# A change to a kernel

A Trainium2 kernel in Tile for eight cores. Each change is traced through the code before it is run; then its result is given, and at the end why.

## The inputs

From the reference program:

~~~python
kernel_name = 'mk_recurrent_d1_jaxref_r4_7b965c'
~~~

The reference program's inputs, by name, type and shape, before any split over the cores:

~~~text
L0_attn_x: bfloat16 [4, 1024, 256]
L0_attn_time_mix_k: bfloat16 [256]
L0_attn_time_mix_v: bfloat16 [256]
L0_attn_time_mix_r: bfloat16 [256]
L0_attn_time_decay: bfloat16 [256]
L0_attn_time_first: bfloat16 [256]
L0_attn_Wk: bfloat16 [256, 256]
L0_attn_Wv: bfloat16 [256, 256]
L0_attn_Wr: bfloat16 [256, 256]
L0_attn_Wo: bfloat16 [256, 256]
L0_attn_ln_w: bfloat16 [256]
L0_attn_ln_b: bfloat16 [256]
L0_ffn_router_weight: bfloat16 [8, 256]
L0_ffn_correction_bias: bfloat16 [8]
L0_ffn_w_gate: bfloat16 [8, 256, 128]
L0_ffn_w_up: bfloat16 [8, 256, 128]
L0_ffn_w_down: bfloat16 [8, 128, 256]
L0_ffn_sw_gate: bfloat16 [256, 128]
L0_ffn_sw_up: bfloat16 [256, 128]
L0_ffn_sw_down: bfloat16 [128, 256]
~~~

## The kernel

This version passes the check below.

~~~python
import contextlib
import concourse.bass as bass
from concourse import mybir
from concourse.libnrt import PhysicalAddress, get_dma_mask_from_physical, logical_to_physical_core_id
from concourse.masks import make_identity
F32 = mybir.dt.float32
BF = mybir.dt.bfloat16
ALU = mybir.AluOpType
AF = mybir.ActivationFunctionType
AX = mybir.AxisListType
ET = mybir.EngineType
EPS = 1e-5
def input_shard_spec():
    return {"L0_attn_x": (("core_a", "core_b"), "hbm", None)}
def route(arm, rank, src=None):
    base = arm.logical - arm.logical % 8
    phys = lambda r: logical_to_physical_core_id(base + r, arm.node_id_4, trn_type="TRN2")
    pd = phys(rank)
    pa = PhysicalAddress.from_phys(pd, node_id=arm.node_id_4)
    mask = get_dma_mask_from_physical(int(arm) % 128 if src is None else phys(src), pd)
    return dict(pid=pa.pnc, routing_id=pa.rid, dma_engine_mask=mask)
def arrivals(arm, rank, srcs):
    return sum(bin(route(arm, rank, r)["dma_engine_mask"]).count("1") for r in srcs)
def kernel(tc, ins, outs):
    nc = tc.nc
    with contextlib.ExitStack() as st:
        body(tc, nc, ins, outs[0], st)
def body(tc, nc, ins, out, st):
    V, S, P, T, Y = nc.vector, nc.scalar, nc.gpsimd, nc.tensor, nc.sync
    x = ins["L0_attn_x"][:, :, :].flatten_outer_dims()
    cp = st.enter_context(tc.sbuf_pool(name="const", bufs=1))
    wk = st.enter_context(tc.sbuf_pool(name="work", bufs=8))
    pt = st.enter_context(tc.psum_pool(name="pt", bufs=2))
    pm = st.enter_context(tc.psum_pool(name="pm", bufs=4))
    pf = st.enter_context(tc.psum_pool(name="pf", bufs=2))
    dp = st.enter_context(tc.tile_pool(name="dram", bufs=1, space=bass.MemoryType.DRAM))
    st.enter_context(tc.manual_schedule(engines={ET.PE, ET.Activation, ET.DVE, ET.Pool, ET.SP}))
    def sb(shape, name, dt=F32):
        return cp.tile(shape, dt, name=name)
    stp = [sb([128, 1], f"stp{d}") for d in range(2)]
    hal = sb([128, 2], "hal", BF)
    rec = sb([128, 8, 4, 256], "rec", BF)
    P.memset(hal[:], 0.0)
    wn = [sb([128, 2, 256], f"wn{i}", BF) for i in range(4)]
    vec = sb([128, 7, 2], "vec", BF)
    rwn = sb([8, 256], "rwn", BF)
    xt = [sb([128, 2, 256], f"xt{h}", BF) for h in range(2)]
    xj = lambda j: xt[j // 2][:, j % 2, :]
    cb = sb([128, 8], "cb", BF)
    sg, su = sb([128, 2, 128], "sg", BF), sb([128, 2, 128], "su", BF)
    wg, wu = sb([128, 8, 2, 128], "wg", BF), sb([128, 8, 2, 128], "wu", BF)
    sd, wd = sb([128, 256], "sd", BF), sb([128, 8, 256], "wd", BF)
    def ldw(i, nm, q=Y):
        q.dma_start(out=wn[i][:], in_=ins["L0_attn_" + nm][:, :].rearrange("(p k) c -> p k c", k=2))
    def ldv(i, nm, q=Y):
        q.dma_start(out=vec[:, i, :], in_=ins["L0_attn_" + nm][:].rearrange("(p k) -> p k", k=2))
    for j in range(4):
        Y.dma_start(out=xj(j), in_=x[128 * j:128 * j + 128, :])
    Y.dma_start(out=rwn[:], in_=ins["L0_ffn_router_weight"][:, :])
    ldw(0, "Wk")
    ldv(0, "time_mix_k")
    ldv(1, "ln_w")
    ldv(2, "ln_b")
    ldw(2, "Wr")
    Y.dma_start(out=cb[:], in_=ins["L0_ffn_correction_bias"][:].unsqueeze(0).broadcast_to([128, 8]))
    ldv(3, "time_mix_r")
    def ldgu(w, nm, lo, hi):
        Y.dma_start(out=w[:, lo:hi], in_=ins["L0_ffn_" + nm][lo:hi, :, :].rearrange("e (p k) i -> p e k i", k=2))
    ldgu(wg, "w_gate", 0, 8)
    ldgu(wu, "w_up", 0, 4)
    Y.dma_start(out=sg[:], in_=ins["L0_ffn_sw_gate"][:, :].rearrange("(p k) i -> p k i", k=2))
    Y.dma_start(out=su[:], in_=ins["L0_ffn_sw_up"][:, :].rearrange("(p k) i -> p k i", k=2))
    junk = sb([128, 512], "junk", BF)
    V.memset(junk[:], 0.0)
    e0 = sb([128, 4, 9], "e0")
    V.memset(e0[:, :, 8:9], 1e-20)
    ident = sb([128, 128], "ident", BF)
    make_identity(nc, ident[:])
    ones = sb([128, 128], "ones", BF)
    P.memset(ones[:], 1.0)
    mhalf = sb([128, 4], "mhalf")
    P.memset(mhalf[:], -0.5)
    ldv(4, "time_mix_v", P)
    ldv(5, "time_decay", P)
    ldv(6, "time_first", P)
    ldw(1, "Wv", P)
    ldw(3, "Wo", P)
    cc = st.enter_context(tc.collective(replica_groups=[list(range(8))], shared_outs=[stp[0][:], stp[1][:], hal[:], rec[:]], sems=8))
    even = nc.vector.partition_id() % 2 == 0
    dmy = sb([128, 1], "dmy")
    S.activation(dmy[:], junk[:, 0:1], AF.Sqrt)
    warm = pm.tile([128, 512], F32, name="mm")
    def heat(n):
        for _ in range(n):
            T.matmul(warm[:], junk[:, 0:128], junk[:], start=True, stop=True)
    vf = sb([128, 2, 2], "vf")
    mxk = sb([128, 2, 2], "mxk")
    mxr = sb([128, 2], "mxr")
    mxv = sb([128, 2], "mxv")
    wk_ = sb([128, 2, 2, 256], "wk", BF)
    wv = sb([128, 2, 256], "wv", BF)
    wr = sb([128, 2, 256], "wr", BF)
    wo = sb([128, 2, 256], "wo", BF)
    def wT(i, ps):
        for k in range(2):
            for r in range(2):
                T.transpose(ps[:, k, r * 128:(r + 1) * 128], wn[i][:, r, k::2], ident[:])
    def wev(k, w):
        S.activation(wk_[:, w, k, :], wps[:, k, :], AF.Identity, scale=mxk[:, w, k:k + 1])
    bst = sb([128, 4, 6], "bst")
    mv = sb([128, 4, 2], "mv")
    va = sb([128, 4], "va")
    rs = sb([128, 2, 4], "rs")
    xn = sb([128, 4, 256], "xn", BF)
    xr = sb([128, 4, 256], "xr", BF)
    xT = sb([128, 2, 512], "xT", BF)
    rwT = sb([128, 2, 8], "rwT", BF)
    heat(5)
    rps = pf.tile([128, 2, 8], BF, name="ffn")
    xps_ = []
    for h in range(2):
        xps = pt.tile([128, 2, 256], BF, name="tp")
        for j in range(2):
            for k in range(2):
                T.transpose(xps[:, k, j * 128:(j + 1) * 128], xj(2 * h + j)[:, k::2], ident[:])
        xps_.append(xps)
    S.copy(xT[:, :, 0:256], xps_[0][:])
    for k in range(2):
        T.transpose(rps[:, k, :], rwn[:, k::2], ident[0:8, 0:8])
    heat(1)
    rs1, rs2 = rs[:, 0, :], rs[:, 1, :]
    def xr_(j, eng=V):
        eng.tensor_scalar(xr[:, j, :], xj(j), mv[:, j, 0:1], rs2[:, j:j + 1], ALU.subtract, ALU.mult)
    def xn_(j):
        V.tensor_scalar(xn[:, j, :], xj(j), mv[:, j, 0:1], rs1[:, j:j + 1], ALU.subtract, ALU.mult)
    def var2(hs):
        V.tensor_scalar(va[:, hs], mv[:, hs, 1], 1.0 + EPS, EPS * EPS, ALU.mult, ALU.add)
        S.activation(va[:, hs], va[:, hs], AF.Sqrt)
    lo, hi2 = slice(0, 2), slice(2, 4)
    V.bn_stats(bst[:, 0, :], xj(0))
    V.bn_stats(bst[:, 1, :], xj(1))
    V.bn_aggr(mv[:, 0, :], bst[:, 0, :])
    V.bn_stats(bst[:, 2, :], xj(2))
    V.bn_aggr(mv[:, 1, :], bst[:, 1, :])
    V.bn_stats(bst[:, 3, :], xj(3))
    var2(lo)
    S.copy(xT[:, :, 256:512], xps_[1][:])
    V.bn_aggr(mv[:, 2, :], bst[:, 2, :])
    V.tensor_copy(rwT[:], rps[:])
    V.bn_aggr(mv[:, 3, :], bst[:, 3, :])
    V.reciprocal(rs2[:, lo], va[:, lo])
    var2(hi2)
    S.activation(dmy[:], junk[:, 0:1], AF.Silu)
    xr_(0)
    xr_(1)
    V.reciprocal(rs2[:, hi2], va[:, hi2])
    V.tensor_copy(mxk[:, 0, :], vec[:, 0, :])
    V.tensor_scalar(mxk[:, 1, :], vec[:, 0, :], -1.0, 1.0, ALU.mult, ALU.add)
    xr_(2)
    xr_(3)
    P.tensor_copy(vf[:], vec[:, 1:3, :])
    P.tensor_scalar(rs1[:], mv[:, :, 1], EPS, None, ALU.add)
    P.tensor_tensor(rs1[:], rs1[:], mhalf[:], ALU.pow)
    lg = pf.tile([128, 5, 8], F32, name="ffn")
    wkv = pt.tile([128, 4, 256], BF, name="tp")
    wps, vps = wkv[:, 0:2, :], wkv[:, 2:4, :]
    wT(0, wps)
    for k in range(2):
        T.matmul(lg[:, 4, :], ones[:], rwT[:, k, :], start=(k == 0), stop=(k == 1))
    for j in range(4):
        for k in range(2):
            T.matmul(lg[:, j, :], xT[:, k, j * 128:(j + 1) * 128], rwT[:, k, :], start=(k == 0), stop=(k == 1))
    wT(1, vps)
    rws, l1, sc, sfc = sb([128, 8], "rws"), sb([128, 4, 8], "l1"), sb([128, 4, 8], "sc"), sb([128, 4, 8], "sfc")
    l1r = sb([128, 4, 8], "l1r")
    bc_e = lambda ap: ap.unsqueeze(2).broadcast_to([128, 4, 8])
    bc_j = lambda ap: ap.unsqueeze(1).broadcast_to([128, 4, 8])
    V.tensor_scalar(wk_[:, 0, 0, :], wps[:, 0, :], mxk[:, 0, 0:1], None, ALU.mult)
    wev(0, 1)
    V.tensor_copy(rws[:], lg[:, 4, :])
    hc = sb([128, 2], "hc", BF)
    aT = sb([128, 2, 512], "aT", BF)
    nT = [sb([128, 512], f"nT{k}", BF) for k in range(2)]
    arp = [pm.tile([128, 512], BF, name="mm") for k in range(2)]
    wro = pt.tile([128, 4, 256], BF, name="tp")
    rps_r, ops = wro[:, 0:2, :], wro[:, 2:4, :]
    for j in range(4):
        for k in range(2):
            T.transpose(arp[k][:, j * 128:(j + 1) * 128], xr[:, j, k::2], ident[:])
    for j in range(4):
        T.transpose(ops[:, j // 2, j % 2 * 128:(j % 2 + 1) * 128], wn[3][:, j % 2, j // 2::2], ident[:])
    wT(2, rps_r)
    for k in range(2):
        V.tensor_scalar(aT[:, k, :], arp[k][:], vf[:, 0, k:k + 1], vf[:, 1, k:k + 1], ALU.mult, ALU.add)
    wev(1, 0)
    wev(1, 1)
    S.copy(wv[:], vps)
    V.tensor_tensor(l1[:], bc_j(rws[:]), bc_e(mv[:, :, 0]), ALU.mult)
    V.tensor_copy(hc[:], aT[:, :, 511])
    xn_(0)
    V.tensor_tensor(l1[:], lg[:, 0:4, :], l1[:], ALU.subtract)
    xn_(1)
    V.scalar_tensor_tensor(l1[:], l1[:], 1e-20, bc_e(rs1), ALU.add, ALU.mult)
    S.activation(sc[:], l1[:], AF.Silu)
    decay, first = sb([128, 2], "decay"), sb([128, 2], "first")
    tv, sl, sln = sb([128, 2, 2], "tv"), sb([128, 2, 2], "sl"), sb([128, 2, 2], "sln")
    xn_(2)
    xn_(3)
    V.reciprocal(l1r[:], l1[:])
    S.copy(wr[:], rps_r)
    df = [sb([128, 512], f"df{k}", BF) for k in range(2)]
    dfs = [sb([128, 512], f"dfs{k}", BF) for k in range(2)]
    xv_ = [sb([128, 512], f"xv{k}", BF) for k in range(2)]
    xq = [sb([128, 512], f"xq{k}", BF) for k in range(2)]
    dfr = [sb([128, 512], f"dfr{k}", BF) for k in range(2)]
    def diff(k):
        P.tensor_tensor(df[k][:, 1:512], aT[:, k, 1:512], aT[:, k, 0:511], ALU.subtract)
    diff(0)
    for arm in tc.SwitchCoreId([ET.Pool], n=512):
        r = arm.logical % 8
        if r % 2 == 0:
            cc.remote_dma(hal[:], hc[:], remote_sem=cc.sems[0], local_sem=cc.sems[7], **route(arm, r + 1))
        else:
            cc.wait_inc(cc.sems[0], arrivals(arm, r, [r - 1]), acquire=[hal[:]])
    P.tensor_copy(mxv[:], vec[:, 4, :])
    P.memset(wu[0:1, 4, 0, 0:1], 0.0)
    ldgu(wu, "w_up", 4, 8)
    diff(1)
    for k in range(2):
        P.tensor_tensor(df[k][:, 0:1], aT[:, k, 0:1], hal[:, k:k + 1], ALU.subtract)
    P.memset(wd[0:1, 0, 0:1], 0.0)
    Y.dma_start(out=wd[:], in_=ins["L0_ffn_w_down"][:, :, :].rearrange("e i h -> i e h"))
    Y.dma_start(out=sd[:], in_=ins["L0_ffn_sw_down"][:, :])
    P.tensor_scalar(dfs[1][:], df[1][:], mxv[:, 1:2], None, ALU.mult)
    Kp = [pm.tile([128, 512], F32, name="mm") for d in range(2)]
    def kmain(k, d):
        dd = slice(d * 128, (d + 1) * 128)
        T.matmul(Kp[d][:], wk_[:, 0, k, dd], aT[:, k, :], start=(k == 0), stop=False, skip_group_check=True)
        T.matmul(Kp[d][:, 1:512], wk_[:, 1, k, dd], aT[:, k, 0:511], start=False, stop=False, skip_group_check=True)
    kmain(0, 0)
    kmain(0, 1)
    kmain(1, 0)
    kmain(1, 1)
    nps = [pf.tile([128, 512], BF, name="ffn") for k in range(2)]
    for k in range(2):
        for j in range(4):
            T.transpose(nps[k][:, j * 128:(j + 1) * 128], xn[:, j, k::2], ident[:])
    for d in range(2):
        for k in range(2):
            T.matmul(Kp[d][:, 0:1], wk_[:, 1, k, d * 128:(d + 1) * 128], hal[:, k:k + 1], start=False, stop=(k == 1), skip_group_check=True)
    hhs = {}
    def gu(j, u, mid=None, evac=None):
        tsl = slice(j * 128, (j + 1) * 128)
        es = [8] if u == 2 else range(4 * u, 4 * u + 4)
        n = len(es)
        gp = pm.tile([128, 4, 128], F32, name="mm")
        up = pm.tile([128, 4, 128], F32, name="mm") if u < 2 else gp[:, 1:2, :]
        for dst, w, ws in ((gp, wg, sg), (up, wu, su)):
            if mid is not None and dst is up:
                mid()
            for q, e in enumerate(es):
                for k in range(2):
                    lw = ws[:, k, :] if e == 8 else w[:, e, k, :]
                    T.matmul(dst[:, q, :], lw, nT[k][:, tsl], start=(k == 0), stop=(k == 1))
        a = wk.tile([128, 4, 128], BF, name="a")
        hh = wk.tile([128, 4, 128], BF, name="hh" if u < 2 else "hs")
        hhs[j, u] = hh
        us = wk.tile([128, 4, 128], BF, name="us") if evac is not None else up
        return (lambda: S.activation(a[:, 0:n, :], gp[:, 0:n, :], AF.Silu), lambda: S.copy(us[:, 0:n, :], up[:, 0:n, :]),
                lambda: (evac or V).tensor_tensor(hh[:, 0:n, :], a[:, 0:n, :], us[:, 0:n, :], ALU.mult))
    def cmul(j, u, eng):
        hcb = wk.tile([128, 4, 128], BF, name="hcb")
        eng.tensor_tensor(hcb[:], hhs[j, u][:], cB[:, j, 4 * u:4 * u + 4, :], ALU.mult)
        hhs[j, u] = hcb
    ffns = {}
    def down(j):
        ffns[j] = pf.tile([128, 256], F32, name="ffn")
        for e in [8] + list(range(8)):
            hh = hhs[j, 2] if e == 8 else hhs[j, e // 4]
            T.matmul(ffns[j][:], hh[:, 0 if e == 8 else e % 4, :], sd[:] if e == 8 else wd[:, e, :], start=e == 8, stop=e == 7)
    Kb = sb([128, 2, 512], "Kb", BF)
    Rb, RV = sb([128, 2, 512], "Rb", BF), sb([128, 2, 512], "RV", BF)
    SS, zz = sb([128, 2, 512], "SS", BF), sb([128, 2, 512], "zz", BF)
    hi, sm = sb([128, 8, 2], "hi"), sb([128, 8, 2], "sm")
    gs, g2, gm = sb([128, 8], "gs"), sb([128, 8], "g2"), sb([128, 4, 2], "gm")
    mk, m8, mr = sb([128, 4, 8], "mk"), sb([128, 4, 8], "m8"), sb([128, 4, 8], "mr")
    dn, comb = sb([128, 4], "dn"), sb([128, 4, 8], "comb", BF)
    V.tensor_tensor(sc[:], sc[:], l1r[:], ALU.mult)
    V.tensor_copy(mxr[:], vec[:, 3, :])
    V.tensor_tensor(sfc[:], sc[:], bc_j(cb[:]), ALU.add)
    s4 = sfc[:].rearrange("p j (g q t) -> p (j g) q t", g=2, q=2)
    V.tensor_scalar(tv[:], vec[:, 5:7, :], 1e-20, None, ALU.add)
    V.tensor_copy(nT[1][:], nps[1][:])
    V.tensor_tensor(hi[:], s4[:, :, :, 0], s4[:, :, :, 1], ALU.max)
    V.tensor_tensor(sm[:], s4[:, :, :, 0], s4[:, :, :, 1], ALU.add)
    S.copy(nT[0][:], nps[0][:])
    for d in range(2):
        S.copy(Kb[:, d, :], Kp[d][:])
    S.activation(sl[:], tv[:], AF.Silu)
    S.activation(sln[:], tv[:], AF.Silu, scale=-1.0)
    def xmix(dst, d, k):
        P.tensor_tensor(dst[k][:, 1:512], d[k][:, 1:512], aT[:, k, 0:511], ALU.add)
        P.tensor_tensor(dst[k][:, 0:1], d[k][:, 0:1], hal[:, k:k + 1], ALU.add)
    xmix(xv_, dfs, 1)
    V.tensor_tensor(gs[:], hi[:, :, 0], hi[:, :, 1], ALU.add)
    V.tensor_tensor(g2[:], sm[:, :, 0], sm[:, :, 1], ALU.max)
    V.tensor_tensor(gs[:], gs[:], g2[:], ALU.max)
    gsv = gs[:].rearrange("p (j g) -> p j g", g=2)
    V.tensor_tensor(gm[:, :, 0], gsv[:, :, 0], gsv[:, :, 1], ALU.is_ge)
    V.tensor_tensor(gm[:, :, 1], gsv[:, :, 0], gsv[:, :, 1], ALU.is_lt)
    V.tensor_tensor(mk[:].rearrange("p j (g q) -> p (j g) q", g=2), sfc[:].rearrange("p j (g q) -> p (j g) q", g=2),
                    gm[:].rearrange("p j g -> p (j g)").unsqueeze(2).broadcast_to([128, 8, 4]), ALU.mult)
    for j in range(4):
        V.max(m8[:, j, :], mk[:, j, :])
    V.memset(m8[:, :, 2:8], 1e30)
    V.reciprocal(decay[:], tv[:, 0, :])
    V.reciprocal(first[:], sln[:, 1, :])
    for j in range(4):
        V.match_replace(out=mr[:, j, :], in_to_replace=m8[:, j, :], in_values=mk[:, j, :], imm_value=-1e30)
    V.tensor_tensor(decay[:], sl[:, 0, :], decay[:], ALU.mult)
    V.scalar_tensor_tensor(first[:], sl[:, 1, :], -1.0, first[:], ALU.mult, ALU.mult)
    V.scalar_tensor_tensor(e0[:, :, 0:8], mr[:], -1e30, sc[:], ALU.is_equal, ALU.mult)
    V.tensor_reduce(dn[:], e0[:], AX.X, ALU.add)
    V.reciprocal(dn[:], dn[:])
    V.tensor_tensor(comb[:], e0[:, :, 0:8], bc_e(dn[:]), ALU.mult)
    def rdiff(k):
        S.activation(dfr[k][:], df[k][:], AF.Identity, scale=mxr[:, k:k + 1])
    a00, us00, hh00 = gu(0, 0, None, V)
    a00()
    us00()
    cps = pt.tile([8, 512], BF, name="tp")
    cT = sb([8, 512], "cT", BF)
    a01, us01, hh01 = gu(0, 1, None, V)
    a01()
    S.activation(dfs[0][:], df[0][:], AF.Identity, scale=mxv[:, 0:1])
    xmix(xv_, dfs, 0)
    us01()
    a02, us02, hh02 = gu(0, 2, None, V)
    a02()
    us02()
    a10, _, hh10 = gu(1, 0)
    for j in range(4):
        T.transpose(cps[:, j * 128:(j + 1) * 128], comb[:, j, :], ident[:])
    S.copy(cT[:], cps[:])
    a10()
    cd = dp.tile([4, 8, 128], BF, name="cd")
    Y.dma_start(out=cd[:].rearrange("j e t -> e j t"), in_=cT[:].rearrange("e (j t) -> e j t", j=4))
    cB = sb([128, 4, 8, 128], "cB", BF)
    for j in range(4):
        Y.dma_start(out=cB[:, j, :, :], in_=cd[j:j + 1, :, :].broadcast_to([128, 8, 128]))
    se = [sb([128, 1], f"se{d}") for d in range(2)]
    def scan(d, init, lo=0, hi=512):
        V.tensor_tensor_scan(SS[:, d, lo:hi], decay[:, d:d + 1].broadcast_to([128, hi - lo]), Kb[:, d, lo:hi], init, ALU.mult, ALU.add)
    def pass_state(d, half):
        for arm in tc.SwitchCoreId([ET.Pool], n=512):
            r = arm.logical % 8
            if r % 2 == 0:
                if half == 0:
                    cc.remote_dma(stp[d][:], se[d][:], remote_sem=cc.sems[1 + d], local_sem=cc.sems[7], **route(arm, r + 1))
            elif half == 1:
                cc.wait_inc(cc.sems[1 + d], arrivals(arm, r, [r - 1]), acquire=[stp[d][:]])
    with tc.If(even):
        scan(0, 0.0)
        V.tensor_copy(se[0][:], SS[:, 0, 511:512])
    pass_state(0, 0)
    hh02()
    hh00()
    P.tensor_scalar(dfr[0][:], df[0][:], mxr[:, 0:1], None, ALU.mult)
    pass_state(0, 1)
    with tc.If(even):
        scan(1, 0.0)
        V.tensor_copy(se[1][:], SS[:, 1, 511:512])
    pass_state(1, 0)
    hh10()
    hh01()
    with tc.If(even == 0):
        scan(0, stp[0][:])
    xmix(xq, dfr, 0)
    rdiff(1)
    a11, _, hh11 = gu(1, 1)
    a11()
    hh11()
    pass_state(1, 1)
    xmix(xq, dfr, 1)
    Vp = [pf.tile([128, 512], F32, name="ffn") for d in range(2)]
    for k in (1, 0):
        for d, ps in enumerate(Vp):
            T.matmul(ps[:], wv[:, k, d * 128:(d + 1) * 128], xv_[k][:], start=(k == 1), stop=(k == 0))
    for d in range(2):
        S.copy(RV[:, d, :], Vp[d][:])
    a12, us12, hh12 = gu(1, 2, None, V)
    a12()
    us12()
    hh12()
    with tc.If(even == 0):
        scan(1, stp[1][:])
    a20, _, hh20 = gu(2, 0)
    a20()
    hh20()
    def first_S(d):
        S.activation(zz[:, d, :], SS[:, d, :], AF.Identity, scale=first[:, d:d + 1])
    first_S(0)
    a21, _, hh21 = gu(2, 1)
    a21()
    first_S(1)
    Rp = [pm.tile([128, 512], F32, name="mm") for d in range(2)]
    for k in range(2):
        for d, ps in enumerate(Rp):
            T.matmul(ps[:], wr[:, k, d * 128:(d + 1) * 128], xq[k][:], start=(k == 0), stop=(k == 1))
    for d in range(2):
        S.activation(Rb[:, d, :], Rp[d][:], AF.Tanh, scale=0.5)
    cmul(0, 0, P)
    cmul(0, 1, V)
    cmul(1, 0, P)
    V.tensor_tensor(zz[:], zz[:], Kb[:], ALU.add)
    hh21()
    V.tensor_tensor(zz[:], zz[:], RV[:], ALU.mult)
    a22, _, hh22 = gu(2, 2)
    a22()
    hh22()
    cmul(1, 1, P)
    for d in range(2):
        V.scalar_tensor_tensor(zz[:, d, :], Rb[:, d, :], 1.0, zz[:, d, :], ALU.add, ALU.mult)
    S.activation(wo[:].rearrange("d r (p k) -> d r k p", k=2), ops.rearrange("d r (k p) -> d r k p", k=2), AF.Identity, scale=0.5)
    ss = {}
    def ypsum(j):
        y = pt.tile([128, 256], F32, name="tp")
        for d in range(2):
            T.matmul(y[:], zz[:, d, j * 128:(j + 1) * 128], wo[:, d, :], start=(d == 0), stop=(d == 1))
        return y
    def yadd(j, y):
        ss[j] = wk.tile([128, 256], BF, name="s")
        V.tensor_tensor(ss[j][:], y[:], xn[:, j, :], ALU.add)
    def ymat(j):
        yadd(j, ypsum(j))
    gs_ = {}
    def down_g(j):
        down(j)
        gs_[j] = wk.tile([128, 256], BF, name="g")
        S.activation(gs_[j][:], ffns[j][:], AF.Silu)
    def fin(j):
        V.tensor_tensor(ss[j][:], ss[j][:], gs_[j][:], ALU.mult)
        V.tensor_tensor(rec[:, 0, j, :], ss[j][:], xj(j), ALU.add)
    def send(j, cs=slice(0, 256), n=1):
        for arm in tc.SwitchCoreId([ET.Pool], n=512):
            r = arm.logical % 8
            if r:
                cc.remote_dma(rec[:, r, j, cs], rec[:, 0, j, cs], remote_sem=cc.sems[3 + j], local_sem=cc.sems[7], **route(arm, 0))
            elif n:
                cc.wait_inc(cc.sems[3 + j], n * arrivals(arm, 0, range(1, 8)), acquire=[rec[:, 1:8, j, :]])
    ov = out[:, :, :].flatten_outer_dims().rearrange("(r j p) c -> p r j c", r=8, j=4)
    pid_s = nc.sync.partition_id()
    def store(j, r0=0, r1=8):
        Y.dma_start(out=ov[:, r0:r1, j, :], in_=rec[:, r0:r1, j, :], cond=(pid_s == 0))
    def tail(j):
        fin(j)
        send(j)
        store(j, 0, 1)
        store(j, 1, 8)
    down_g(0)
    cmul(2, 0, P)
    a30, _, hh30 = gu(3, 0, lambda: ymat(0))
    a30()
    tail(0)
    cmul(2, 1, P)
    hh30()
    down_g(1)
    ymat(1)
    tail(1)
    cmul(3, 0, P)
    a31, _, hh31 = gu(3, 1)
    a31()
    hh31()
    ymat(2)
    def down_h(j):
        gs_[j] = []
        for h in range(2):
            hs = slice(h * 128, (h + 1) * 128)
            fh = pf.tile([128, 128], F32, name="ffn")
            for n, e in enumerate(list(range(8)) + [8]):
                hh = hhs[j, 2] if e == 8 else hhs[j, e // 4]
                T.matmul(fh[:], hh[:, 0 if e == 8 else e % 4, :], sd[:, hs] if e == 8 else wd[:, e, hs], start=n == 0, stop=n == 8)
            g = wk.tile([128, 128], BF, name="gh")
            S.activation(g[:], fh[:], AF.Silu)
            gs_[j].append(g)
    def tail_h(j, mid=None):
        for h, g in enumerate(gs_[j]):
            hs = slice(h * 128, (h + 1) * 128)
            if mid is not None and h == 1:
                mid[1]()
            V.tensor_tensor(ss[j][:, hs], ss[j][:, hs], g[:], ALU.mult)
            if mid is not None and h == 0:
                mid[0]()
            V.tensor_tensor(rec[:, 0, j, hs], ss[j][:, hs], xj(j)[:, hs], ALU.add)
            send(j, hs, 2 * h)
    down_h(2)
    a32, _, hh32 = gu(3, 2)
    a32()
    y3 = ypsum(3)
    tail_h(2, [lambda: cmul(3, 1, V), hh32])
    yadd(3, y3)
    store(2, 0, 1)
    down_h(3)
    tail_h(3)
    store(2, 1, 8)
    store(3, 0, 1)
    store(3, 1, 8)
    for arm in tc.SwitchCoreId([ET.Pool], n=512):
        r = arm.logical % 8
        n = 6 * arrivals(arm, 0, [r]) if r else 0
        if r % 2 == 0:
            n += 3 * arrivals(arm, r + 1, [r])
        cc.wait_inc(cc.sems[7], n, acquire_for_writing=[rec[:, 0, :, :], hc[:], se[0][:], se[1][:]], block_collective=True)
~~~

## The check

Each version is built for the chip and then run in the instruction-level simulator with its race detector on. The run must end, and the outputs must be finite and agree with the reference within bounds. A version can fail by a data race, a semaphore race, a deadlock, NaN or inf, wrong values, a read of memory that it has not written, or a refusal by the build. The simulator fills memory that was never written with NaN and refuses most reads of bytes that still belong to an earlier tile. Tile gives a tile its slot at its first write; tiles of one tag take their slots in the order in which the code first writes them, while other ready work may be reordered; a deadlock over slots is found when the kernel is built.

## Change 1, to the kernel above

~~~diff
--- before.py
+++ after.py
@@ -338,10 +338,11 @@
     a02, us02, hh02 = gu(0, 2, None, V)
     a02()
     us02()
-    a10, _, hh10 = gu(1, 0)
-    for j in range(4):
-        T.transpose(cps[:, j * 128:(j + 1) * 128], comb[:, j, :], ident[:])
-    S.copy(cT[:], cps[:])
+    def comb_T():
+        for j in range(4):
+            T.transpose(cps[:, j * 128:(j + 1) * 128], comb[:, j, :], ident[:])
+        S.copy(cT[:], cps[:])
+    a10, _, hh10 = gu(1, 0, comb_T)
     a10()
     cd = dp.tile([4, 8, 128], BF, name="cd")
     Y.dma_start(out=cd[:].rearrange("j e t -> e j t"), in_=cT[:].rearrange("e (j t) -> e j t", j=4))
@@ -365,23 +366,24 @@
     pass_state(0, 0)
     hh02()
     hh00()
-    P.tensor_scalar(dfr[0][:], df[0][:], mxr[:, 0:1], None, ALU.mult)
+    P.tensor_scalar(wo[:].rearrange("d r (p k) -> d r k p", k=2), ops.rearrange("d r (k p) -> d r k p", k=2), 0.5, None, ALU.mult)
     pass_state(0, 1)
-    with tc.If(even):
+    rdiff(0)
+    hh10()
+    with tc.If(even) as branch:
         scan(1, 0.0)
         V.tensor_copy(se[1][:], SS[:, 1, 511:512])
-    pass_state(1, 0)
-    hh10()
-    hh01()
-    with tc.If(even == 0):
+    with branch.Else():
         scan(0, stp[0][:])
     xmix(xq, dfr, 0)
-    rdiff(1)
+    pass_state(1, 0)
     a11, _, hh11 = gu(1, 1)
     a11()
+    rdiff(1)
     hh11()
+    hh01()
+    xmix(xq, dfr, 1)
     pass_state(1, 1)
-    xmix(xq, dfr, 1)
     Vp = [pf.tile([128, 512], F32, name="ffn") for d in range(2)]
     for k in (1, 0):
         for d, ps in enumerate(Vp):
@@ -393,35 +395,36 @@
     us12()
     hh12()
     with tc.If(even == 0):
-        scan(1, stp[1][:])
+        scan(1, stp[1][:], 0, 256)
     a20, _, hh20 = gu(2, 0)
     a20()
     hh20()
+    with tc.If(even == 0):
+        scan(1, SS[:, 1, 255:256], 256)
     def first_S(d):
         S.activation(zz[:, d, :], SS[:, d, :], AF.Identity, scale=first[:, d:d + 1])
     first_S(0)
-    a21, _, hh21 = gu(2, 1)
-    a21()
-    first_S(1)
+    P.tensor_tensor(zz[:, 0, :], zz[:, 0, :], Kb[:, 0, :], ALU.add)
     Rp = [pm.tile([128, 512], F32, name="mm") for d in range(2)]
     for k in range(2):
         for d, ps in enumerate(Rp):
             T.matmul(ps[:], wr[:, k, d * 128:(d + 1) * 128], xq[k][:], start=(k == 0), stop=(k == 1))
     for d in range(2):
         S.activation(Rb[:, d, :], Rp[d][:], AF.Tanh, scale=0.5)
+    V.scalar_tensor_tensor(zz[:, 1, :], SS[:, 1, :], first[:, 1:2], Kb[:, 1, :], ALU.mult, ALU.add)
+    a21, _, hh21 = gu(2, 1)
+    a21()
+    V.tensor_tensor(zz[:], zz[:], RV[:], ALU.mult)
     cmul(0, 0, P)
     cmul(0, 1, V)
     cmul(1, 0, P)
-    V.tensor_tensor(zz[:], zz[:], Kb[:], ALU.add)
-    hh21()
-    V.tensor_tensor(zz[:], zz[:], RV[:], ALU.mult)
     a22, _, hh22 = gu(2, 2)
     a22()
+    for d in range(2):
+        V.scalar_tensor_tensor(zz[:, d, :], Rb[:, d, :], 1.0, zz[:, d, :], ALU.add, ALU.mult)
+    hh21()
     hh22()
     cmul(1, 1, P)
-    for d in range(2):
-        V.scalar_tensor_tensor(zz[:, d, :], Rb[:, d, :], 1.0, zz[:, d, :], ALU.add, ALU.mult)
-    S.activation(wo[:].rearrange("d r (p k) -> d r k p", k=2), ops.rearrange("d r (k p) -> d r k p", k=2), AF.Identity, scale=0.5)
     ss = {}
     def ypsum(j):
         y = pt.tile([128, 256], F32, name="tp")
@@ -457,10 +460,11 @@
         send(j)
         store(j, 0, 1)
         store(j, 1, 8)
+    a30, _, hh30 = gu(3, 0)
+    a30()
     down_g(0)
     cmul(2, 0, P)
-    a30, _, hh30 = gu(3, 0, lambda: ymat(0))
-    a30()
+    ymat(0)
     tail(0)
     cmul(2, 1, P)
     hh30()
~~~

### Trace

1. The hunks in the diff's order.
 a. `comb_T` now runs as `mid` of `gu(1, 0, comb_T)`. It touches `cps` (tag "tp"), `cT` and tag "mm".
 b. `P.tensor_scalar(dfr[0]...)` gives way to `P.tensor_scalar(wo..., ops..., 0.5, ...)`, and `rdiff(0)` on S now writes `dfr[0]`. `hh10` moves up.
 c. `with tc.If(even) as branch` holds `scan(1, 0.0)`, and `branch.Else()` holds `scan(0, stp[0][:])`. `pass_state(1, 0)` comes after `xmix(xq, dfr, 0)`. `rdiff(1)`, `hh01` and `xmix(xq, dfr, 1)` move.
 d. The odd cores' scan of d=1 is split at column 256, the second part starting from `SS[:, 1, 255:256]`.
 e. `zz` is built in two parts, on P for d=0 and on V for d=1. `Rp` comes before `gu(2, 1)`, and the S activation into `wo` is removed.
 f. `gu(3, 0)` comes before `down_g(0)`, and `ymat(0)` is no longer a `mid`.

2. Hunk a: does `comb_T` as `mid` upset PE order or slots? In `gu`, `mid()` runs when `dst is up`, so PE does the gp matmuls, then four transposes into `cps`, then the up matmuls. `comb` is written by V before this, with no wait on `gu(1, 0)`. S then runs the `cT` copy and `a10`. The "tp" order is xps0, xps1, `wkv`, `wro`, `cps`, y0. With bufs=2, `cps` takes `wkv`'s slot, whose last readers `wev(1, 1)` and `S.copy(wv[:], vps)` are long before. `cd` reads `cT` after the hook. This place closes.

3. Hunk a again, "mm" slots with bufs=4. Counting from `warm` as 1: arp0 2, arp1 3, Kp0 4, Kp1 1, gp00 2, up00 3, gp01 4, up01 1, gp02 2, gp10 3, up10 4, gp11 1, up11 2, gp12 3, gp20 4, up20 1. gp20 needs `hh10`, the V read of up10, which stands earlier in V order. gp11 needs `us01`, an S copy, already issued. The later position of `hh01` is harmless because it reads the SBUF tile `us`.

4. Hunk b, the new line: `P.tensor_scalar(wo[:].rearrange(...), ops.rearrange(...), 0.5, None, ALU.mult)`. `P` is `nc.gpsimd`, from `V, S, P, T, Y = nc.vector, nc.scalar, nc.gpsimd, nc.tensor, nc.sync`. Which memory holds `ops`? `rps_r, ops = wro[:, 0:2, :], wro[:, 2:4, :]`, and `wro = pt.tile([128, 4, 256], BF, name="tp")`, with `pt` opened by `tc.psum_pool(name="pt", bufs=2)`. So the input lies in PSUM, written there by the transposes of `wn[3]`. Is there a copy into SBUF under the name `ops` between the two? No line rebinds it: `S.copy(wr[:], rps_r)` copies only the other half of the tile. The removed line read the same `ops` with `S.activation`, and ScalarE has a PSUM port. The Trainium skill's PSUM page states that GpSimd has neither a read nor a write port to PSUM and that a GpSimd instruction with a PSUM operand fails the verifier of the compiler back end. The line is in no `If` and no core switch, so it is emitted on all eight cores. It names its engine explicitly, so no engine choice can send it elsewhere.

5. Could this line be lawful by another route? Every other P compute instruction in the kernel takes SBUF operands, among them `hal`, `df`, `dfs`, `vec`, `rs1`, `aT`, `wd`, `wu`. `P.tensor_copy(vf[:], vec[:, 1:3, :])` reads a `cp` tile. The new line is therefore the sole Pool access to a `psum_pool` tile. Its output `wo` is an SBUF tile and is fine; only the input offends.

6. Hunk b, rest: who writes `dfr[0]` before `xmix(xq, dfr, 0)`? `rdiff(0)` on S does, from `df[0]` and `mxr`, both written long before. S gets there after `a10`, which waits on PE only, so no wait on Pool goes round.

7. Hunk c: does the If/Else cut a needed order? On even cores `se[1]` is written in the If, and `pass_state(1, 0)` sends it afterwards. On odd cores `scan(0, stp[0][:])` follows `pass_state(0, 1)`, whose `wait_inc` acquires `stp[0]`. The even core's send of `se[0]` at `pass_state(0, 0)` needs its own scan 0 and no scan of the odd core, so for the scans odd waits on even and not the reverse. `with branch.Else():` directly follows its If.

8. Hunk d: odd cores run columns 0:256 from `stp[1][:]` after `pass_state(1, 1)`, then 256:512 from `SS[:, 1, 255:256]`, which the first call has just written. Both are on V, and Tile tracks the read after write. The start value is bf16 where it used to be fp32, one rounding at one column; whether the reference bound notices is doubtful, but values are not reached if the build stops.

9. Hunk e: `zz[:, 0, :]` is written by `first_S(0)` on S, then by P with `Kb`. `zz[:, 1, :]` is written by V as SS*first+Kb, all SBUF operands. `V.tensor_tensor(zz[:], zz[:], RV[:], ALU.mult)` reads both, after both. Slots from step 3: Rp0 takes 2 (needs `hh11`), Rp1 takes 3 (gp12, read by `a12` and `us12`), gp21 4, up21 1 (needs `hh20`), gp22 2 (needs the Rb read of Rp0). None of these waits points forward in the code.

10. Hunk f: gp30 takes 3 after Rp1's Tanh, and up30 takes 4 after `a21`. `down_g(0)` needs `hcb` from the earlier cmuls. y0's matmul reads `wo` and so waits for the read of `ops` that fills it. Tag "hh" has eight tiles for bufs=8.

11. Weighing: the Pool read of `ops` in PSUM is certain on every schedule and is met when the kernel is built, before any simulated value, race or wait. The bf16 start value of step 8 is only a small numerical doubt. The forecast is a refusal by the build.

Verdict before the run: the build refuses it (chance of passing: 3 in 100).

### Result

The version was refused by the build.

~~~text
ValueError: I-1279 (InstTensorScalarPtr): ins[0], tensor 'tp_271', is in PSUM, which the Pool engine (nc.gpsimd) cannot read or write, and the compiler refuses it. Issue this instruction on nc.vector or nc.scalar, or give it a tensor in SBUF
~~~

## Trying a fix

Step 4 found this fault: instruction I-1279 is the `P.tensor_scalar` into `wo`, and its ins[0], tensor 'tp_271', is `ops`, half of the PSUM tile `wro` with tag "tp". An engine with a PSUM port must do the read; VectorE keeps the place and the form.

~~~diff
--- before.py
+++ after.py
@@ -367,5 +367,5 @@
     hh02()
     hh00()
-    P.tensor_scalar(wo[:].rearrange("d r (p k) -> d r k p", k=2), ops.rearrange("d r (k p) -> d r k p", k=2), 0.5, None, ALU.mult)
+    V.tensor_scalar(wo[:].rearrange("d r (p k) -> d r k p", k=2), ops.rearrange("d r (k p) -> d r k p", k=2), 0.5, None, ALU.mult)
     pass_state(0, 1)
     rdiff(0)
~~~

VectorE may read PSUM and write `wo` in SBUF, and it already scales `wps` this way. The line waits only for early accesses to `wro`, so no cycle arises, and y0 comes after it. The other Pool operands lie in SBUF. What remains is the split scan's bf16 start value from `SS[:, 1, 255:256]`, either as a refused operand or as one rounding, and an unseen order fault. A pass is likely. Chance of passing: 86 in 100.

The patched version passed the check.

The run confirms that the version builds and meets the bounds once `V.tensor_scalar` fills `wo`; it was not run on a chip. The patch cures the fault: PSUM is now read by an engine with a port to it. It gives up only the move of this work to Pool and adds one instruction to the V stream. `S.activation` with `scale=0.5` is the other engine choice. The other hunks passed together, none tested alone.

## Why change 1 failed

The rule that decides the case is that GpSimd can neither read nor write PSUM. The build's message states it, and so does the Trainium skill's PSUM page. Before the change `ops` was read through `S.activation(wo[:]..., AF.Identity, scale=0.5)`, and ScalarE can read PSUM; that choice of engine protected the line.

On a chip. The build refuses this version, so no program exists and nothing reaches a chip.

The trace in hindsight. Step 4 decided it: it followed `P` to `nc.gpsimd` and `ops` to the `psum_pool` tile, and found no copy in between. The recount of the slots agrees: with four "mm" slots Rp0 takes 2 and gp30 takes 3; with two "tp" slots `cps` takes `wkv`'s; tag "hh" has eight tiles.

The numerical doubt of step 8 is settled for the check by the patched version, which keeps the split scan with its bf16 start value and passes. The reorderings closed in steps 2, 3, 6, 7, 9 and 10 stand in that version too and raised no fault.

To carry over. When a change moves an instruction to GpSimd or adds one there, trace each operand name, inputs and output alike, back through its slices to the pool that made the tile. An operand in a PSUM pool makes the instruction illegal.
